# A change to a kernel

A Trainium2 kernel in Tile for eight cores. Each change is traced through the code before it is run; then its result is given, and at the end why.

## The inputs

From the reference program:

~~~python
kernel_name = 'mk_xattn_ffn_d1_seqx_r4_bf0003'
~~~

The reference program's inputs, by name, type and shape, before any split over the cores:

~~~text
x: bfloat16 [32, 112, 256]
ctx_768: bfloat16 [32, 375, 192]
L0_xattn_Wq: bfloat16 [256, 512]
L0_xattn_Wk: bfloat16 [192, 512]
L0_xattn_Wv: bfloat16 [192, 512]
L0_xattn_Wout: bfloat16 [512, 256]
L0_xattn_bout: bfloat16 [256]
L0_ffn_Wr: bfloat16 [256, 8]
L0_ffn_rb: bfloat16 [8]
L0_ffn_W1: bfloat16 [8, 256, 512]
L0_ffn_W2: bfloat16 [8, 512, 256]
L0_ffn_W3: bfloat16 [8, 256, 512]
L0_ffn_Ws1: bfloat16 [256, 512]
L0_ffn_Ws2: bfloat16 [512, 256]
L0_ffn_Ws3: bfloat16 [256, 512]
~~~

## The kernel

This version passes the check below.

~~~python
import concourse.bass as bass
import concourse.tile as tile
from concourse import mybir
from concourse import replica_groups as rg
from concourse import dve_ops
from concourse.masks import make_identity, make_upper_triangular
BF = mybir.dt.bfloat16
F32 = mybir.dt.float32
HF = mybir.dt.float16
ACT = mybir.ActivationFunctionType
ALU = mybir.AluOpType
AX = mybir.AxisListType
NB, T, D, S, C, H, DH = 4, 112, 256, 375, 192, 8, 64
J = 125
TOK = NB * T
E, HID = 8, 512
HT = 2 * T
BIG = 3.0e38
ETS = mybir.EngineType
GENG = [ETS.PE, ETS.Activation, ETS.DVE, ETS.Pool]
SHARD = ("core_a", "core_b", "hbm")
def input_shard_spec():
    return {"x": (SHARD, None, None), "ctx_768": (SHARD, None, None)}
def kernel(tc, ins, outs):
    nc = tc.nc
    x_in, ctx_in = ins["x"], ins["ctx_768"]
    out = outs[0]
    with tc.sbuf_pool(name="const", bufs=1) as cp, tc.sbuf_pool(name="work", bufs=3) as wp:
        x = cp.tile([T, NB, D], BF, name="x")
        ctx = cp.tile([J, NB, 3, C], BF, name="ctx")
        wq = cp.tile([128, 2, 512], BF, name="wq")
        wk = cp.tile([96, 2, 512], BF, name="wk")
        wv = cp.tile([96, 2, 512], BF, name="wv")
        wo = cp.tile([128, 4, D], BF, name="wo")
        cr = ctx_in[:, :, :].rearrange("b (p r) c -> p b r c", r=3)
        nc.sync.dma_start(out=ctx[:, 0:1], in_=cr[:, 0:1])
        nc.scalar.dma_start(out=x[:], in_=x_in[:, :, :].rearrange("b t d -> t b d"))
        nc.sync.dma_start(out=wk[:], in_=ins["L0_xattn_Wk"][:, :].rearrange("(k p) n -> p k n", p=96))
        nc.scalar.dma_start(out=wq[:], in_=ins["L0_xattn_Wq"][:, :].rearrange("(k p) n -> p k n", p=128))
        nc.sync.dma_start(out=wv[:], in_=ins["L0_xattn_Wv"][:, :].rearrange("(k p) n -> p k n", p=96))
        nc.sync.dma_start(out=ctx[:, 1:4], in_=cr[:, 1:4])
        nc.sync.dma_start(out=wo[:], in_=ins["L0_xattn_Wout"][:, :].rearrange("(k p) n -> p k n", p=128))
        ident = cp.tile([128, 128], BF, name="ident")
        w1 = cp.tile([128, 9, 2, HID], BF, name="w1")
        w3 = cp.tile([128, 9, 2, HID], BF, name="w3")
        w2 = cp.tile([128, 9, 4, D], BF, name="w2")
        nc.sync.dma_start(out=w1[:, 8], in_=ins["L0_ffn_Ws1"][:, :].rearrange("(k p) n -> p k n", p=128))
        nc.sync.dma_start(out=w3[:, 8], in_=ins["L0_ffn_Ws3"][:, :].rearrange("(k p) n -> p k n", p=128))
        nc.sync.dma_start(out=w2[:, 8], in_=ins["L0_ffn_Ws2"][:, :].rearrange("(k p) n -> p k n", p=128))
        for e in range(E):
            nc.sync.dma_start(out=w1[:, e], in_=ins["L0_ffn_W1"][e, :, :].rearrange("(k p) n -> p k n", p=128))
            nc.sync.dma_start(out=w3[:, e], in_=ins["L0_ffn_W3"][e, :, :].rearrange("(k p) n -> p k n", p=128))
            nc.sync.dma_start(out=w2[:, e], in_=ins["L0_ffn_W2"][e, :, :].rearrange("(k p) n -> p k n", p=128))
        idh = cp.tile([128, 128], HF, name="idh")
        mhalf = cp.tile([T, NB], F32, name="mhalf")
        qT = cp.tile([128, 4, TOK], HF, name="qT")
        kT = cp.tile([128, 4, NB, S], HF, name="kT")
        v = cp.tile([J, NB, 3, H, DH + 1], HF, name="v")
        ctxT = cp.tile([96, NB, 2, 3, J], BF, name="ctxT")
        xb = cp.tile([T, NB, D], F32, name="xb")
        oT = cp.tile([128, NB, 4, T], HF, name="oT")
        x1 = cp.tile([T, NB, D], F32, name="x1")
        xnT = cp.tile([128, 2, TOK], HF, name="xnT")
        x2T = cp.tile([128, 2, TOK], HF, name="x2T")
        mv = cp.tile([T, 2, NB, 2], F32, name="mv")
        rz = cp.tile([T, NB, 2, 4], F32, name="rz")
        rs = cp.tile([T, 2, NB], F32, name="rs")
        def ln_stats(src, i, b):
            st = wp.tile([T, 6], F32, name="bnst")
            nc.vector.bn_stats(out=st[:], in_=src)
            nc.vector.bn_aggr(out=mv[:, i, b, :], in_=st[:])
        def ln_rstd(i, lo, hi):
            nc.vector.tensor_scalar(out=rs[:, i, lo:hi], in0=mv[:, i, lo:hi, 1], scalar1=1e-5, scalar2=None, op0=ALU.add)
            nc.gpsimd.tensor_tensor(out=rs[:, i, lo:hi], in0=rs[:, i, lo:hi], in1=mhalf[:, 0:hi - lo], op=ALU.pow)
        def ln_apply(dst, src, i, b):
            nc.vector.tensor_scalar(out=dst, in0=src, scalar1=mv[:, i, b, 0:1], scalar2=rs[:, i, b:b + 1], op0=ALU.subtract, op1=ALU.mult)
        xn = cp.tile([T, NB, D], HF, name="xn")
        x2 = cp.tile([128, NB, D], HF, name="x2")
        yT = [cp.tile([128, 2, 704], BF, name=f"yT{i}") for i in range(2)]
        mine = cp.tile([T, NB, D], BF, name="mine")
        every = cp.tile([T, NB, 8, D], BF, name="every")
        orr = out[:, :, :].rearrange("(r b) t d -> t b r d", r=8)
        zz = cp.tile([128, 512], BF, name="zz")
        bout = cp.tile([T, D], BF, name="bout")
        rb = cp.tile([T, E], BF, name="rb")
        wr = cp.tile([128, 2, E], BF, name="wr")
        lt = cp.tile([T, T], BF, name="lt")
        ones = cp.tile([T, 128], BF, name="ones")
        iota1 = cp.tile([128, 256], BF, name="iota1")
        iota8 = cp.tile([T, E], F32, name="iota8")
        sidx = cp.tile([T, 4], F32, name="sidx")
        exs = [cp.tile([J, 3, 2, 4, 128], BF, name=f"ex{i}") for i in range(2)]
        class Half:
            pass
        ybuf = [cp.tile([128, 2, 256], BF, name=f"ye{i}") for i in range(3)]
        hs = []
        for i in range(2):
            q = Half()
            q.i, q.b0, q.t0 = i, 2 * i, i * HT
            q.rkm = cp.tile([128, 2, E], F32, name=f"rkm{i}")
            q.wf = cp.tile([128, 2, E], HF, name=f"wf{i}")
            hs.append(q)
        A, B = hs
        with tc.psum_pool(name="ps", bufs=2) as pp:
            def consts():
                nc.gpsimd.dma_start(out=bout[:], in_=ins["L0_xattn_bout"][:].unsqueeze(0).to_broadcast([T, D]))
                nc.gpsimd.dma_start(out=rb[:], in_=ins["L0_ffn_rb"][:].unsqueeze(0).to_broadcast([T, E]))
                nc.gpsimd.dma_start(out=wr[:], in_=ins["L0_ffn_Wr"][:, :].rearrange("(k p) n -> p k n", p=128))
                make_upper_triangular(nc, lt[:], val=1.0, diag=False)
                nc.gpsimd.memset(ones[:], 1.0)
                nc.gpsimd.iota(iota1[:], pattern=[[1, 256]], base=1, channel_multiplier=0, allow_small_or_imprecise_dtypes=True)
                nc.gpsimd.iota(iota8[:], pattern=[[1, E]], base=0, channel_multiplier=0, allow_small_or_imprecise_dtypes=True)
                nc.gpsimd.iota(sidx[:], pattern=[[T, 4]], base=0, channel_multiplier=1, allow_small_or_imprecise_dtypes=True)
                for t in exs:
                    nc.gpsimd.memset(t[:, :, :, :, T:128], 0.0)
                nc.gpsimd.memset(v[:, :, :, :, DH:DH + 1], 1.0)
                nc.gpsimd.memset(x2[96:128], 0.0)
                for t in ybuf:
                    nc.gpsimd.memset(t[:], 0.0)
                for q in hs:
                    nc.gpsimd.memset(q.rkm[:], 0.0)
                    nc.gpsimd.memset(q.wf[:], 0.0)
            def load_ctx(b, eng="v"):
                pt = pp.tile([96, 2, 3, 128], BF, name="mm")
                for r in range(3):
                    for k in range(2):
                        nc.tensor.transpose(pt[:, k, r, 0:J], ctx[:, b, r, k * 96:(k + 1) * 96], ident[:J, :J])
                (nc.scalar.copy if eng == "a" else nc.vector.tensor_copy)(out=ctxT[:, b], in_=pt[:, :, :, 0:J])
            def kproj(b, m, eng):
                pk = pp.tile([128, S], F32, name="mm")
                for k in range(2):
                    nc.tensor.matmul(pk[:], wk[:, k, m * 128:(m + 1) * 128], ctxT[:, b, k].rearrange("p r j -> p (r j)"), start=k == 0, stop=k == 1)
                if eng == "a":
                    nc.scalar.copy(out=kT[:, m, b, :], in_=pk[:])
                else:
                    nc.vector.tensor_copy(out=kT[:, m, b, :], in_=pk[:])
            def vproj(b, r, eng):
                pv = pp.tile([J, 512], F32, name="mm")
                for k in range(2):
                    nc.tensor.matmul(pv[:], ctxT[:, b, k, r, :], wv[:, k, :], start=k == 0, stop=k == 1)
                src = pv[:].rearrange("p (h d) -> p h d", h=H)
                if eng == "a":
                    nc.scalar.copy(out=v[:, b, r, :, 0:DH], in_=src)
                else:
                    nc.vector.tensor_copy(out=v[:, b, r, :, 0:DH], in_=src)
            def qtrans(h):
                pt = pp.tile([128, 2, HT], HF, name="mm")
                for b in range(2):
                    for k in range(2):
                        nc.tensor.transpose(pt[:, k, b * T:(b + 1) * T], xn[:, 2 * h + b, k * 128:(k + 1) * 128], idh[:T, :T])
                nc.vector.tensor_copy(out=xnT[:, :, h * HT:(h + 1) * HT], in_=pt[:])
            def qproj(h, m, eng):
                hs_ = slice(h * HT, (h + 1) * HT)
                pq = pp.tile([128, HT], F32, name="mm")
                for k in range(2):
                    nc.tensor.matmul(pq[:], wq[:, k, m * 128:(m + 1) * 128], xnT[:, k, hs_], start=k == 0, stop=k == 1)
                (nc.scalar.copy if eng == "a" else nc.vector.tensor_copy)(out=qT[:, m, hs_], in_=pq[:])
            def scores(b, r):
                ex = exs[b % 2]
                if 1:
                    s = pp.tile([J, 2, 512], F32, name="s")
                    for m in range(4):
                        for g in range(2):
                            nc.tensor.matmul(s[:, g, m * T:(m + 1) * T], kT[g * 64:(g + 1) * 64, m, b, r * J:(r + 1) * J],
                                             qT[g * 64:(g + 1) * 64, m, b * T:(b + 1) * T], start=True, stop=True)
                    nc.scalar.activation(out=ex[:, r, :, :, 0:T], in_=s[:, :, 0:4 * T].rearrange("p g (m t) -> p g m t", m=4), func=ACT.Exp, scale=0.125)
            def av(b):
                ex = exs[b % 2]
                po = pp.tile([128, 2, 4, 128], F32, name="po", bufs=1)
                for m in range(4):
                    for g in range(2):
                        for r in range(3):
                            nc.tensor.matmul(po[:, g, m, 0:DH + 1], ex[:, r, g, m, :], v[:, b, r, 2 * m + g, :], start=r == 0, stop=r == 2)
                pos_[b] = po
            def norm(b):
                po = pos_[b]
                nc.vector.reciprocal(out=rz[:, b], in_=po[0:T, :, :, DH])
                o = wp.tile([T, 4, 2, DH], HF, name="o", bufs=2)
                nc.vector.tensor_tensor(out=o[:].rearrange("p m g d -> p g m d"), in0=po[0:T, :, :, 0:DH],
                                        in1=rz[:, b].unsqueeze(3).to_broadcast([T, 2, 4, DH]), op=ALU.mult)
                os_[b] = o
            def otrans(b):
                pt = pp.tile([128, 4, T], HF, name="mm")
                for m in range(4):
                    nc.tensor.transpose(pt[:, m, :], os_[b][:, m].rearrange("p g d -> p (g d)"), idh[:T, :T])
                nc.vector.tensor_copy(out=oT[:, b], in_=pt[:])
            os_, pos_ = {}, {}
            def oproj(b):
                px = pp.tile([T, D], F32, name="mm")
                for m in range(4):
                    nc.tensor.matmul(px[:], oT[:, b, m, :], wo[:, m, :], start=m == 0, stop=m == 3)
                nc.vector.tensor_tensor(out=x1[:, b, :], in0=px[:], in1=xb[:, b, :], op=ALU.add)
            def stats2(b):
                ln_stats(x1[:, b, :], 1, b)
                ln_rstd(1, b, b + 1)
            def ln2(b):
                ln_apply(x2[0:T, b, :], x1[:, b, :], 1, b)
            def x2t(b, eng="v"):
                pt = pp.tile([128, 2, T], HF, name="mm")
                for k in range(2):
                    nc.tensor.transpose(pt[:, k, :], x2[0:T, b, k * 128:(k + 1) * 128], idh[:T, :T])
                (nc.scalar.copy if eng == "a" else nc.vector.tensor_copy)(out=x2T[:, :, b * T:(b + 1) * T], in_=pt[:])
            def ptile(shape, dt=F32):
                return pp.tile(shape, dt, name="mm")
            def safe1(q):
                z = rz[:, q.b0:q.b0 + 2].rearrange("p b g m -> p (b g m)")
                lo = wp.tile([T, 16], BF, name="lo", bufs=1)
                q.cok = wp.tile([T, 16], BF, name="cok", bufs=1)
                nc.vector.tensor_scalar(out=lo[:], in0=z, scalar1=1e-30, scalar2=None, op0=ALU.is_ge)
                nc.vector.scalar_tensor_tensor(out=q.cok[:], in0=z, scalar=1e20, in1=lo[:], op0=ALU.is_le, op1=ALU.mult)
            def safe2(q):
                pc = ptile([1, 16])
                nc.tensor.matmul(pc[:], ones[:, 0:1], q.cok[:], start=True, stop=True)
                q.cnt = wp.tile([1, 1], mybir.dt.int32, name="cnt")
                with nc.allow_low_precision(reason="a count up to 1792"):
                    nc.vector.tensor_reduce(out=q.cnt[:], in_=pc[:], axis=AX.X, op=ALU.add)
            def guard(q):
                _, vals = nc.values_load_multi_w_load_instructions(q.cnt[:], engines=GENG, min_val=0, max_val=16 * T,
                                                                   skip_runtime_bounds_check_because="a sum of 16 x 112 zeros and ones")
                with tc.If(vals[0] < 16 * T, preferred_fallthrough_block=False):
                    for b in (q.b0, q.b0 + 1):
                        exact(b)
                    if q.i:
                        w = wp.tile([1, 1], F32, name="f")
                        nc.scalar.activation(out=w[:], in_=x1[0:1, 0, 0:1], func=ACT.Silu)
            def exact(b):
                p, pn = (mine[:, 2 * i:2 * i + 2, :].rearrange("p b d -> p (b d)")[:, 0:S] for i in range(2))
                pT = yT[1][0:J, 0, 0:3 * T].rearrange("p (r t) -> p r t", r=3)
                of = yT[1][:, 1, 0:4 * T].rearrange("p (m t) -> p m t", m=4)
                for m in range(4):
                    for g in range(2):
                        gs = slice(g * 64, (g + 1) * 64)
                        ps = ptile([T, S])
                        nc.tensor.matmul(ps[:], qT[gs, m, b * T:(b + 1) * T], kT[gs, m, b, :], start=True, stop=True)
                        f = wp.tile([T, 4], F32, name="f")
                        nc.vector.tensor_reduce(out=f[:, 0:1], in_=ps[:], axis=AX.X, op=ALU.max)
                        nc.vector.tensor_scalar(out=f[:, 1:2], in0=f[:, 0:1], scalar1=-0.125, scalar2=None, op0=ALU.mult)
                        nc.scalar.activation(out=p, in_=ps[:], func=ACT.Exp, bias=f[:, 1:2], scale=0.125, accum_out=f[:, 2:3])
                        nc.vector.reciprocal(out=f[:, 3:4], in_=f[:, 2:3])
                        nc.vector.tensor_scalar(out=pn, in0=p, scalar1=f[:, 3:4], scalar2=None, op0=ALU.mult)
                        pt = ptile([J, 3, T], BF)
                        for r in range(3):
                            nc.tensor.transpose(pt[:, r], pn[:, r * J:(r + 1) * J], ident[:T, :T])
                        nc.scalar.copy(out=pT, in_=pt[:])
                        po = ptile([64, T])
                        for r in range(3):
                            nc.tensor.matmul(po[:], v[:, b, r, 2 * m + g, 0:DH], pT[:, r], start=r == 0, stop=r == 2)
                        nc.scalar.copy(out=of[gs, m], in_=po[:])
                px = ptile([T, D])
                for m in range(4):
                    nc.tensor.matmul(px[:], of[:, m], wo[:, m, :], start=m == 0, stop=m == 3)
                nc.vector.tensor_tensor(out=x1[:, b, :], in0=px[:], in1=xb[:, b, :], op=ALU.add)
                stats2(b)
                ln2(b)
                x2t(b)
            def route1(q):
                q.pl = ptile([T, 2, E])
                for b in range(2):
                    for k in range(2):
                        nc.tensor.matmul(q.pl[:, b, :], x2T[:, k, q.t0 + b * T:q.t0 + (b + 1) * T], wr[:, k, :], start=k == 0, stop=k == 1)
                sel = wp.tile([T, 2, E], F32, name="sel")
                lg = wp.tile([T, 2, E], F32, name="lg", bufs=1)
                yield
                nc.vector.scalar_tensor_tensor(out=sel[:], in0=q.pl[:], scalar=0.0625, in1=rb[:].unsqueeze(1).to_broadcast([T, 2, E]), op0=ALU.mult, op1=ALU.add)
                nc.scalar.copy(out=lg[:], in_=q.pl[:])
                mx = wp.tile([T, 2, 8], F32, name="mx")
                ix = wp.tile([T, 2, 8], mybir.dt.uint32, name="ix")
                yield
                for b in range(2):
                    nc.vector.max(out=mx[:, b], in_=sel[:, b])
                yield
                for b in range(2):
                    nc.vector.max_index(out=ix[:, b], in_max=mx[:, b], in_values=sel[:, b])
                yield
                idx = wp.tile([T, 2, 2], F32, name="idx")
                nc.vector.tensor_copy(out=idx[:].rearrange("p k b -> p b k"), in_=ix[:, :, 0:2])
                yield
                G = wp.tile([T, 2, 2, 2, E], BF, name="G")
                q.G = G
                i8 = iota8[:].unsqueeze(1).to_broadcast([T, 4, E])
                ib = idx[:].rearrange("p k b -> p (k b)").unsqueeze(2).to_broadcast([T, 4, E])
                for k in range(2):
                    i8 = iota8[:].unsqueeze(1).to_broadcast([T, 2, E])
                    ib = idx[:, k].unsqueeze(2).to_broadcast([T, 2, E])
                    nc.vector.tensor_tensor(out=G[:, k, 0], in0=i8, in1=ib, op=ALU.is_equal)
                    nc.vector.tensor_tensor(out=G[:, k, 1], in0=i8, in1=ib, op=ALU.is_gt)
                yield
                q.M = wp.tile([T, 2, 2, E], BF, name="M")
                nc.vector.tensor_tensor(out=q.M[:], in0=G[:, 0], in1=G[:, 1], op=ALU.add)
                q.df = wp.tile([T, 2, E], F32, name="df")
                t2 = wp.tile([T, 2, E], F32, name="t2")
                dl = q.dl = wp.tile([T, 2], F32, name="dl")
                nc.vector.tensor_tensor(out=q.df[:], in0=G[:, 0, 0], in1=G[:, 1, 0], op=ALU.subtract)
                yield
                nc.vector.tensor_tensor(out=t2[:], in0=q.df[:], in1=lg[:], op=ALU.mult)
                yield
                nc.vector.tensor_reduce(out=dl[:], in_=t2[:], axis=AX.X, op=ALU.add)
            def shapes(q, h):
                ns = q.ns
                if 1:
                    nc.tensor.move_shape(q.sp[h:h + 4], [[(1, n)] for n in ns[h:h + 4]])
                    nc.vector.move_shape(q.sv[h:h + 4], [[(1, n)] for n in ns[h:h + 4]])
                    nc.scalar.move_shape(q.sa[h:h + 4], [[(1, n), (256, 2)] for n in ns[h:h + 4]])
                    nc.scalar.move_shape(q.sb[h:h + 4], [[(1, n), (256, 4)] for n in ns[h:h + 4]])
                    nc.vector.move_shape(q.sw[h:h + 4], [[(1, n), (256, 2)] for n in ns[h:h + 4]])
            def route2(q):
                M = q.M
                rk = ptile([128, 4, 2 * E])
                q.rk = rk
                cn = rk[:, 2, :].rearrange("p (s e) -> p s e", s=2)
                for b in range(2):
                    nc.tensor.matmul(cn, ones[:], M[:, :, b, :], start=b == 0, stop=b == 1)
                nc.tensor.matmul(rk[0:T, 0, 0:E], lt[:], M[:, 0, 0, :], start=True, stop=True)
                nc.tensor.matmul(rk[0:T, 0, E:2 * E], lt[:], M[:, 0, 1, :], start=True, stop=False)
                nc.tensor.matmul(rk[0:T, 0, E:2 * E], ones[:, 0:T], M[:, 0, 0, :], start=False, stop=True)
                ci = wp.tile([1, 2, E], mybir.dt.int32, name="ci")
                nc.vector.tensor_scalar(out=ci[:, 0], in0=rk[0:1, 2, 0:E], scalar1=1.0, scalar2=None, op0=ALU.max)
                nc.vector.tensor_copy(out=ci[:, 1], in_=rk[0:1, 2, E:2 * E])
                q.ci = ci
                nc.vector.scalar_tensor_tensor(out=q.rkm[0:T], in0=rk[0:T, 0, :].rearrange("p (b e) -> p b e", b=2), scalar=1.0, in1=M[:, 0], op0=ALU.add, op1=ALU.mult)
                q.pos = wp.tile([T, 2, E], F32, name="pos")
                offc = wp.tile([T, E], F32, name="offc")
                nc.vector.tensor_copy(out=offc[:], in_=rk[0:T, 2, E:2 * E])
                nc.vector.tensor_tensor(out=q.pos[:], in0=rk[0:T, 0, :].rearrange("p (b e) -> p b e", b=2), in1=offc[:].unsqueeze(1).to_broadcast([T, 2, E]), op=ALU.add)
            def route3(q):
                q.th = wp.tile([T, 2], F32, name="th")
                nc.scalar.activation(out=q.th[:], in_=q.dl[:], func=ACT.Tanh, scale=0.03125)
                t2 = wp.tile([T, 2, E], F32, name="t2")
                nc.vector.tensor_tensor(out=t2[:], in0=q.df[:], in1=q.th[:].unsqueeze(2).to_broadcast([T, 2, E]), op=ALU.mult)
                nc.vector.tensor_tensor(out=q.wf[0:T], in0=t2[:], in1=q.M[:, 0], op=ALU.add)
            def late_regs(q):
                _, v4 = nc.values_load_multi_w_load_instructions(q.ci[:, 1, 4:8], engines=[ETS.DVE], min_val=0, max_val=2 * HT,
                                                                 skip_runtime_bounds_check_because="a prefix sum of counts of 448 slots")
                q.offv = {5: v4[1], 7: v4[3]}
            def regs(q):
                q.offv = {}
                ci = q.ci
                _, ns = nc.values_load_multi_w_load_instructions(ci[:, 0], engines=[ETS.PE, ETS.Activation, ETS.DVE], min_val=1, max_val=HT,
                                                                 skip_runtime_bounds_check_because="a count of tokens, at least 1")
                _, q.off = nc.values_load_multi_w_load_instructions(ci[:, 1], engines=[ETS.Pool], min_val=0, max_val=2 * HT,
                                                                   skip_runtime_bounds_check_because="a prefix sum of counts of 448 slots")
                s0 = q.i * E
                q.sp = [nc.tensor.shape_register(s0 + e) for e in range(E)]
                q.sa = [nc.scalar.shape_register(s0 + e) for e in range(E)]
                q.sb = [nc.scalar.shape_register(16 + s0 + e) for e in range(E)]
                q.sv = [nc.vector.shape_register(s0 + e) for e in range(E)]
                q.sw = [nc.vector.shape_register(16 + s0 + e) for e in range(E)]
                q.ns = ns
            def places(q):
                pk = wp.tile([T, 2, 2, E], F32, name="pk")
                for k in range(2):
                    nc.vector.tensor_tensor(out=pk[:, k], in0=q.G[:, k, 0], in1=q.pos[:], op=ALU.mult)
                pkr = wp.tile([T, 4], F32, name="pkr")
                nc.vector.tensor_reduce(out=pkr[:], in_=pk[:].rearrange("p k b e -> p (k b) e"), axis=AX.X, op=ALU.add)
                pkh = wp.tile([T, 4], HF, name="pkh")
                nc.vector.tensor_copy(out=pkh[:], in_=pkr[:])
                yield
                pr = ptile([128, 4, T])
                for j in range(4):
                    nc.tensor.matmul(pr[:, j], pkh[:, j:j + 1].to_broadcast([T, 128]), idh[0:T, 0:T], start=True, stop=True)
                prs = wp.tile([T, 2, HT], HF, name="prs", bufs=1)
                nc.scalar.copy(out=prs[:].rearrange("p k t -> p (k t)"), in_=pr[0:T].rearrange("p j t -> p (j t)"))
                yield
                eq = wp.tile([T, 2, 4, HT], HF, name="eq", bufs=1)
                q.PT = wp.tile([T, 4, HT], HF, name="PT", bufs=2)
                for c in range(4):
                    for k in range(2):
                        nc.vector.tensor_scalar(out=eq[:, k, c], in0=prs[:, k], scalar1=sidx[:, c:c + 1], scalar2=None, op0=ALU.is_equal)
                    (nc.vector if q.i else nc.gpsimd).tensor_tensor(out=q.PT[:, c], in0=eq[:, 0, c], in1=eq[:, 1, c], op=ALU.add)
                    yield
            def shared_up(q, pr, defer=False):
                if pr == 0:
                    q.hTs = wp.tile([128, 4, 256], BF, name="hTs", bufs=2)
                hT = q.hTs
                if 1:
                    pt = pp.tile([128, 2, 2, 256], F32, name="s")
                    for i, w in ((0, w3), (1, w1)):
                        for j in range(2):
                            m = pr * 2 + j
                            for k in range(2):
                                nc.tensor.matmul(pt[:, i, j, 0:HT], w[:, 8, k, m * 128:(m + 1) * 128], x2T[:, k, q.t0:q.t0 + HT], start=k == 0, stop=k == 1)
                    sl = wp.tile([128, 2, 256], BF, name="sl")
                    nc.scalar.activation(out=sl[:, :, 0:HT], in_=pt[:, 0, :, 0:HT], func=ACT.Silu)
                    mul = lambda: nc.vector.tensor_tensor(out=hT[:, pr * 2:pr * 2 + 2, 0:HT], in0=pt[:, 1, :, 0:HT], in1=sl[:, :, 0:HT], op=ALU.mult)
                    return mul if defer else mul()
            def shared_down(q, b):
                hT = q.hTs
                if 1:
                    py = ptile([T, D])
                    for m in range(4):
                        nc.tensor.matmul(py[:], hT[:, m, b * T:(b + 1) * T], w2[:, 8, m, :], start=m == 0, stop=m == 3)
                    nc.vector.tensor_tensor(out=x1[:, q.b0 + b, :], in0=py[:], in1=x1[:, q.b0 + b, :], op=ALU.add)
            st = {}
            def pick(q, e):
                sv = q.sv[e]
                P = wp.tile([128, 2, 256], BF, name="P", bufs=4)
                st[q.i, e] = P
                for b in range(2):
                    nc.vector.tensor_scalar(out=P[:, b, 0:HT].shape_from_register(sv), in0=iota1[:, 0:HT].shape_from_register(sv),
                                            scalar1=q.rkm[:, b, e:e + 1], scalar2=None, op0=ALU.is_equal)
            def gather(q, e):
                sp, sa3 = q.sp[e], q.sb[e]
                P = st[q.i, e]
                g = pp.tile([128, 4, 256], F32, name="po", bufs=1)
                for c in range(2):
                    for b in range(2):
                        nc.tensor.matmul(g[:, c, 0:HT].shape_from_register(sp), x2[:, q.b0 + b, c * 128:(c + 1) * 128], P[:, b, 0:HT].shape_from_register(sp),
                                         start=b == 0, stop=b == 1)
                for i in range(2):
                    for b in range(2):
                        nc.tensor.matmul(g[:, 2 + i, 0:HT].shape_from_register(sp), q.wf[:, b, e:e + 1].to_broadcast([128, 128]), P[:, b, 0:HT].shape_from_register(sp),
                                         start=b == 0, stop=b == 1)
                xg = wp.tile([128, 4, 256], BF, name="xg", bufs=5)
                nc.scalar.activation(out=xg[:, :, 0:HT].shape_from_register(sa3), in_=g[:, :, 0:HT].shape_from_register(sa3), func=ACT.Copy)
                st[q.i, e] = [xg, None]
            def up(q, e, pr):
                sp, sa, sw = q.sp[e], q.sa[e], q.sw[e]
                xg = st[q.i, e][0]
                if pr == 0:
                    st[q.i, e][1] = wp.tile([128, 4, 256], BF, name="hT", bufs=4)
                hT = st[q.i, e][1]
                pt = pp.tile([128, 2, 2, 256], F32, name="s")
                for i, w in ((0, w3), (1, w1)):
                    for j in range(2):
                        m = pr * 2 + j
                        for k in range(2):
                            nc.tensor.matmul(pt[:, i, j, 0:HT].shape_from_register(sp), w[:, e, k, m * 128:(m + 1) * 128],
                                             xg[:, k, 0:HT].shape_from_register(sp), start=k == 0, stop=k == 1)
                sl = wp.tile([128, 2, 256], BF, name="sl")
                nc.scalar.activation(out=sl[:, :, 0:HT].shape_from_register(sa), in_=pt[:, 0, :, 0:HT].shape_from_register(sa), func=ACT.Silu)
                nc.vector.custom_op(dve_ops.TENSOR_MUL_SAT, out=hT[:, pr * 2:pr * 2 + 2, 0:HT].shape_from_register(sw), in0=pt[:, 1, :, 0:HT].shape_from_register(sw),
                                    in1=sl[:, :, 0:HT].shape_from_register(sw), s0=BIG, s1=-BIG)
            def down(q, e):
                sp, sv = q.sp[e], q.sv[e]
                xg, hT = st.pop((q.i, e))
                y = ptile([128, 2, 256])
                for c in range(2):
                    for m in range(4):
                        nc.tensor.matmul(y[:, c, 0:HT].shape_from_register(sp), w2[:, e, m, c * 128:(c + 1) * 128], hT[:, m, 0:HT].shape_from_register(sp),
                                         start=m == 0, stop=m == 3)
                ye = ybuf[(q.i * E + e) % len(ybuf)]
                nc.vector.custom_op(dve_ops.TENSOR_MUL_SAT, out=ye[:, :, 0:HT].shape_from_register(q.sw[e]), in0=y[:, :, 0:HT].shape_from_register(q.sw[e]),
                                    in1=xg[:, 2:4, 0:HT].shape_from_register(q.sw[e]), s0=BIG, s1=-BIG)
                if e in q.offv:
                    nc.vector.tensor_copy(out=yT[q.i][:, :, bass.ds(q.offv[e], HT)], in_=ye[:, :, 0:HT])
                else:
                    nc.gpsimd.tensor_copy(out=yT[q.i][:, :, bass.ds(q.off[e], HT)], in_=ye[:, :, 0:HT])
            def combine(q, cc):
                ys = wp.tile([T, 4, D], BF, name="ys", bufs=1)
                for h in range(2):
                    pt = ptile([T, 2, D], BF)
                    for c in range(2):
                        for k in range(2):
                            nc.tensor.transpose(pt[:, c, k * 128:(k + 1) * 128], yT[q.i][:, k, (2 * h + c) * T:(2 * h + c + 1) * T], ident[:])
                    if h == 0:
                        nc.scalar.copy(out=ys[:, 0:2], in_=pt[:])
                    else:
                        nc.vector.tensor_copy(out=ys[:, 2:4], in_=pt[:])
                yield
                for b in range(2):
                    py = ptile([T, D])
                    for c in range(4):
                        nc.tensor.matmul(py[:], q.PT[:, c, b * T:(b + 1) * T], ys[:, c, :], start=c == 0, stop=c == 3)
                    bb = q.b0 + b
                    nc.vector.scalar_tensor_tensor(out=mine[:, bb], in0=py[:], scalar=0.5, in1=x1[:, bb, :], op0=ALU.mult, op1=ALU.add)
                    yield
            def send(cc, bs):
                for arm in tc.SwitchCoreId([ETS.Pool, ETS.SP]):
                    rank = arm.logical % 8
                    pas = [rg.PhysicalAddress.from_phys(rg.logical_to_physical_core_id(arm.logical - rank + r, arm.node_id_4), node_id=arm.node_id_4) for r in range(8)]
                    masks = [rg.get_dma_mask_from_physical(p.phys, pas[0].phys) for p in pas]
                    for b in bs:
                        cc.remote_dma(every[:, b, rank], mine[:, b], remote_sem=cc.sems[b], pid=pas[0].pnc, routing_id=pas[0].rid, dma_engine_mask=masks[rank])
                    if rank == 0:
                        for b in bs:
                            cc.wait_inc(cc.sems[b], sum(bin(m).count("1") for m in masks), acquire=[every[:, b]])
                            nc.sync.dma_start(out=orr[:, b], in_=every[:, b])
            def warm(n, cols=512, tag="mm"):
                pd = pp.tile([128, 1024] if tag == "s" else [128, 512], F32, name=tag)
                for _ in range(n):
                    nc.tensor.matmul(pd[:, 0:cols], zz[:, 0:128], zz[:, 0:cols], start=True, stop=True)
            def attention():
                make_identity(nc, ident[:])
                nc.gpsimd.memset(mhalf[:], -0.5)
                nc.vector.memset(zz[:], 0.0)
                nc.vector.tensor_copy(out=idh[:], in_=ident[:])
                warm(5)
                load_ctx(0)
                warm(2)
                for b in range(2):
                    ln_stats(x[:, b, :], 0, b)
                ln_rstd(0, 0, 2)
                for b in range(2, NB):
                    ln_stats(x[:, b, :], 0, b)
                ln_rstd(0, 2, NB)
                for b in range(2):
                    ln_apply(xn[:, b, :], x[:, b, :], 0, b)
                consts()
                for m in range(4):
                    kproj(0, m, "a")
                    warm(1, tag="s")
                vproj(0, 0, "a")
                qtrans(0)
                vproj(0, 1, "a")
                warm(1, tag="s")
                for m in range(4):
                    qproj(0, m, "a" if m % 2 else "v")
                for b in range(2, NB):
                    ln_apply(xn[:, b, :], x[:, b, :], 0, b)
                load_ctx(1)
                nc.gpsimd.tensor_tensor(out=xb[:], in0=x[:], in1=bout[:].unsqueeze(1).to_broadcast([T, NB, D]), op=ALU.add)
                scores(0, 0)
                scores(0, 1)
                ra = route1(A)
                def ra1(k):
                    for _ in range(k):
                        next(ra, None)
                for b in range(3):
                    kproj(b + 1, 0, "v")
                    if b:
                        ln2(b - 1)
                    kproj(b + 1, 1, "a")
                    if b == 0:
                        scores(0, 2)
                        vproj(0, 2, "a")
                    kproj(b + 1, 2, "v")
                    if b:
                        av(b)
                        norm(b)
                    kproj(b + 1, 3, "a")
                    if b:
                        x2t(b - 1, "a")
                    if b == 2:
                        warm(2, tag="s")
                        guard(A)
                        ra1(1)
                        warm(2, tag="s")
                    if b < 2:
                        load_ctx(b + 2)
                    if b == 0:
                        qtrans(1)
                        av(0)
                        norm(0)
                    scores(b + 1, 0)
                    vproj(b + 1, 0, "v")
                    if b == 2:
                        ra1(4)
                    if b == 1:
                        safe1(A)
                    if b == 0:
                        qproj(1, 0, "v")
                        qproj(1, 1, "v")
                    otrans(b)
                    scores(b + 1, 1)
                    vproj(b + 1, 1, "a")
                    if b == 2:
                        ra1(2)
                    oproj(b)
                    if b == 0:
                        qproj(1, 2, "v")
                        qproj(1, 3, "v")
                    stats2(b)
                    if b == 1:
                        safe2(A)
                    if b == 2:
                        ra1(9)
                        route2(A)
                    scores(b + 1, 2)
                    vproj(b + 1, 2, "a")
            def ffn(cc):
                rb_ = route1(B)
                def rb1(k):
                    for _ in range(k):
                        next(rb_, None)
                ln2(2)
                av(3)
                norm(3)
                route3(A)
                tw = wp.tile([1, 1], F32, name="f")
                nc.scalar.activation(out=tw[:], in_=x1[0:1, 0, 0:1], func=ACT.Silu)
                regs(A)
                shapes(A, 0)
                x2t(2, "a")
                mul0 = shared_up(A, 0, True)
                pick(A, 0)
                otrans(3)
                mul0()
                gather(A, 0)
                mul1 = shared_up(A, 1, True)
                oproj(3)
                stats2(3)
                pick(A, 1)
                mul1()
                gather(A, 1)
                safe1(B)
                ln2(3)
                shapes(A, 4)
                items = [(A, 0), (A, 1), (B, -1)] + [(A, e) for e in range(2, E)] + [(B, e) for e in range(E)]
                n = len(items)
                pa, pb, ca, cb = places(A), places(B), combine(A, cc), combine(B, cc)
                def go_up(i, pr):
                    if i < n:
                        q, e = items[i]
                        shared_up(q, pr) if e < 0 else up(q, e, pr)
                def go_pick(i):
                    if i < n and items[i][1] >= 0:
                        pick(*items[i])
                def go_gather(i):
                    if i < n and items[i][1] >= 0:
                        gather(*items[i])
                def go_down(i):
                    if i >= 0:
                        q, e = items[i]
                        if e < 0:
                            shared_down(q, 0)
                            shared_down(q, 1)
                        else:
                            down(q, e)
                def nx(g, k=1):
                    return lambda: [next(g, None) for _ in range(k)]
                mid = {2: [nx(rb_, 2)], 3: [nx(rb_, 2)]}
                pre = {0: [lambda: x2t(3, "a"), lambda: safe2(B)], 2: [nx(rb_, 2)], 3: [nx(rb_, 9)],
                       4: [nx(pa)], 5: [nx(pa)], 6: [nx(pa)], 7: [nx(pa)], 8: [nx(pa), lambda: shapes(B, 4)], 9: [nx(pa), nx(pb)], 10: [nx(pb)], 11: [nx(pb)],
                       12: [nx(pb)], 13: [nx(pb)], 14: [nx(pb)]}
                post = {0: [lambda: shared_down(A, 0)], 1: [lambda: guard(B), nx(rb_)], 2: [lambda: shared_down(A, 1)], 4: [lambda: route3(B), lambda: route2(B)],
                        5: [lambda: regs(B), lambda: shapes(B, 0)],
                        12: [nx(ca)], 13: [nx(ca)], 14: [nx(ca), lambda: late_regs(B)], 15: [lambda: send(cc, (0, 1))]}
                def run(table, i):
                    for f in table.get(i, ()):
                        f()
                for i in range(n + 2):
                    go_up(i, 0)
                    go_pick(i + 3)
                    run(mid, i)
                    go_up(i, 1)
                    go_gather(i + 2)
                    run(pre, i)
                    go_down(i - 2)
                    if i >= 15:
                        warm(1)
                    run(post, i)
                warm(3)
                for _ in cb:
                    pass
            with tc.collective(replica_groups=[list(range(8))], shared_outs=[every[:]], sems=NB) as cc:
                with tc.manual_schedule(engines={ETS.PE, ETS.Activation, ETS.DVE, ETS.Pool}):
                    attention()
                    ffn(cc)
                send(cc, (2, 3))
~~~

## The check

Each version is built for the chip and then run in the instruction-level simulator with its race detector on. The run must end, and the outputs must be finite and agree with the reference within bounds. A version can fail by a data race, a semaphore race, a deadlock, NaN or inf, wrong values, a read of memory that it has not written, or a refusal by the build. The simulator fills memory that was never written with NaN and refuses most reads of bytes that still belong to an earlier tile. Tile gives a tile its slot at its first write; tiles of one tag take their slots in the order in which the code first writes them, while other ready work may be reordered; a deadlock over slots is found when the kernel is built.

## Change 1, to the kernel above

~~~diff
--- before.py
+++ after.py
@@ -99,6 +99,12 @@
             q.i, q.b0, q.t0 = i, 2 * i, i * HT
             q.rkm = cp.tile([128, 2, E], F32, name=f"rkm{i}")
             q.wf = cp.tile([128, 2, E], HF, name=f"wf{i}")
+            q.ns, q.offv = {}, {}
+            q.sp = [nc.tensor.shape_register(i * E + e) for e in range(E)]
+            q.sa = [nc.scalar.shape_register(i * E + e) for e in range(E)]
+            q.sb = [nc.scalar.shape_register(16 + i * E + e) for e in range(E)]
+            q.sv = [nc.vector.shape_register(i * E + e) for e in range(E)]
+            q.sw = [nc.vector.shape_register(16 + i * E + e) for e in range(E)]
             hs.append(q)
         A, B = hs
         with tc.psum_pool(name="ps", bufs=2) as pp:
@@ -295,14 +301,6 @@
                 nc.vector.tensor_tensor(out=t2[:], in0=q.df[:], in1=lg[:], op=ALU.mult)
                 yield
                 nc.vector.tensor_reduce(out=dl[:], in_=t2[:], axis=AX.X, op=ALU.add)
-            def shapes(q, h):
-                ns = q.ns
-                if 1:
-                    nc.tensor.move_shape(q.sp[h:h + 4], [[(1, n)] for n in ns[h:h + 4]])
-                    nc.vector.move_shape(q.sv[h:h + 4], [[(1, n)] for n in ns[h:h + 4]])
-                    nc.scalar.move_shape(q.sa[h:h + 4], [[(1, n), (256, 2)] for n in ns[h:h + 4]])
-                    nc.scalar.move_shape(q.sb[h:h + 4], [[(1, n), (256, 4)] for n in ns[h:h + 4]])
-                    nc.vector.move_shape(q.sw[h:h + 4], [[(1, n), (256, 2)] for n in ns[h:h + 4]])
             def route2(q):
                 M = q.M
                 rk = ptile([128, 4, 2 * E])
@@ -332,20 +330,25 @@
                 _, v4 = nc.values_load_multi_w_load_instructions(q.ci[:, 1, 4:8], engines=[ETS.DVE], min_val=0, max_val=2 * HT,
                                                                  skip_runtime_bounds_check_because="a prefix sum of counts of 448 slots")
                 q.offv = {5: v4[1], 7: v4[3]}
-            def regs(q):
-                q.offv = {}
-                ci = q.ci
-                _, ns = nc.values_load_multi_w_load_instructions(ci[:, 0], engines=[ETS.PE, ETS.Activation, ETS.DVE], min_val=1, max_val=HT,
-                                                                 skip_runtime_bounds_check_because="a count of tokens, at least 1")
-                _, q.off = nc.values_load_multi_w_load_instructions(ci[:, 1], engines=[ETS.Pool], min_val=0, max_val=2 * HT,
-                                                                   skip_runtime_bounds_check_because="a prefix sum of counts of 448 slots")
-                s0 = q.i * E
-                q.sp = [nc.tensor.shape_register(s0 + e) for e in range(E)]
-                q.sa = [nc.scalar.shape_register(s0 + e) for e in range(E)]
-                q.sb = [nc.scalar.shape_register(16 + s0 + e) for e in range(E)]
-                q.sv = [nc.vector.shape_register(s0 + e) for e in range(E)]
-                q.sw = [nc.vector.shape_register(16 + s0 + e) for e in range(E)]
-                q.ns = ns
+            def regs(q, engs):
+                why = "a count of tokens, at least 1, or a prefix sum of counts of 448 slots"
+                for e in engs:
+                    if e == ETS.Pool:
+                        _, q.off = nc.values_load_multi_w_load_instructions(q.ci[:, 1], engines=[e], min_val=0, max_val=2 * HT, skip_runtime_bounds_check_because=why)
+                    else:
+                        _, q.ns[e] = nc.values_load_multi_w_load_instructions(q.ci[:, 0], engines=[e], min_val=1, max_val=HT, skip_runtime_bounds_check_because=why)
+            def shapes(q, h, engs):
+                r = slice(h, h + 4)
+                for e in engs:
+                    ns = q.ns[e][r]
+                    if e == ETS.PE:
+                        nc.tensor.move_shape(q.sp[r], [[(1, n)] for n in ns])
+                    elif e == ETS.DVE:
+                        nc.vector.move_shape(q.sv[r], [[(1, n)] for n in ns])
+                        nc.vector.move_shape(q.sw[r], [[(1, n), (256, 2)] for n in ns])
+                    else:
+                        nc.scalar.move_shape(q.sa[r], [[(1, n), (256, 2)] for n in ns])
+                        nc.scalar.move_shape(q.sb[r], [[(1, n), (256, 4)] for n in ns])
             def places(q):
                 pk = wp.tile([T, 2, 2, E], F32, name="pk")
                 for k in range(2):
@@ -366,7 +369,7 @@
                 for c in range(4):
                     for k in range(2):
                         nc.vector.tensor_scalar(out=eq[:, k, c], in0=prs[:, k], scalar1=sidx[:, c:c + 1], scalar2=None, op0=ALU.is_equal)
-                    (nc.vector if q.i else nc.gpsimd).tensor_tensor(out=q.PT[:, c], in0=eq[:, 0, c], in1=eq[:, 1, c], op=ALU.add)
+                    (nc.vector if q.i and c > 1 else nc.gpsimd).tensor_tensor(out=q.PT[:, c], in0=eq[:, 0, c], in1=eq[:, 1, c], op=ALU.add)
                     yield
             def shared_up(q, pr, defer=False):
                 if pr == 0:
@@ -456,7 +459,7 @@
                         nc.scalar.copy(out=ys[:, 0:2], in_=pt[:])
                     else:
                         nc.vector.tensor_copy(out=ys[:, 2:4], in_=pt[:])
-                yield
+                    yield
                 for b in range(2):
                     py = ptile([T, D])
                     for c in range(4):
@@ -573,29 +576,32 @@
                     for _ in range(k):
                         next(rb_, None)
                 ln2(2)
+                tw = wp.tile([1, 1], F32, name="f")
+                nc.scalar.activation(out=tw[:], in_=x1[0:1, 0, 0:1], func=ACT.Silu)
+                regs(A, [ETS.DVE, ETS.Activation, ETS.Pool])
+                shapes(A, 0, [ETS.DVE, ETS.Activation])
                 av(3)
                 norm(3)
                 route3(A)
-                tw = wp.tile([1, 1], F32, name="f")
-                nc.scalar.activation(out=tw[:], in_=x1[0:1, 0, 0:1], func=ACT.Silu)
-                regs(A)
-                shapes(A, 0)
                 x2t(2, "a")
+                pick(A, 0)
                 mul0 = shared_up(A, 0, True)
-                pick(A, 0)
                 otrans(3)
+                regs(A, [ETS.PE])
+                shapes(A, 0, [ETS.PE])
                 mul0()
                 gather(A, 0)
+                pick(A, 1)
+                oproj(3)
                 mul1 = shared_up(A, 1, True)
-                oproj(3)
                 stats2(3)
-                pick(A, 1)
+                gather(A, 1)
                 mul1()
-                gather(A, 1)
                 safe1(B)
                 ln2(3)
-                shapes(A, 4)
-                items = [(A, 0), (A, 1), (B, -1)] + [(A, e) for e in range(2, E)] + [(B, e) for e in range(E)]
+                pick(A, 2)
+                shapes(A, 4, [ETS.DVE, ETS.Activation, ETS.PE])
+                items = [(A, 0), (A, 1), (A, 2), (B, -1)] + [(A, e) for e in range(3, E)] + [(B, e) for e in range(E)]
                 n = len(items)
                 pa, pb, ca, cb = places(A), places(B), combine(A, cc), combine(B, cc)
                 def go_up(i, pr):
@@ -618,13 +624,14 @@
                             down(q, e)
                 def nx(g, k=1):
                     return lambda: [next(g, None) for _ in range(k)]
-                mid = {2: [nx(rb_, 2)], 3: [nx(rb_, 2)]}
-                pre = {0: [lambda: x2t(3, "a"), lambda: safe2(B)], 2: [nx(rb_, 2)], 3: [nx(rb_, 9)],
-                       4: [nx(pa)], 5: [nx(pa)], 6: [nx(pa)], 7: [nx(pa)], 8: [nx(pa), lambda: shapes(B, 4)], 9: [nx(pa), nx(pb)], 10: [nx(pb)], 11: [nx(pb)],
+                AL = [ETS.DVE, ETS.Activation, ETS.PE]
+                mid = {2: [nx(rb_, 3)], 3: [nx(rb_, 9)]}
+                pre = {0: [lambda: x2t(3, "a"), lambda: safe2(B)], 2: [nx(rb_, 3)],
+                       5: [nx(pa)], 6: [nx(pa)], 7: [nx(pa)], 8: [nx(pa), lambda: shapes(B, 4, AL)], 9: [nx(pa), nx(pb)], 10: [nx(pb)], 11: [nx(pb)],
                        12: [nx(pb)], 13: [nx(pb)], 14: [nx(pb)]}
-                post = {0: [lambda: shared_down(A, 0)], 1: [lambda: guard(B), nx(rb_)], 2: [lambda: shared_down(A, 1)], 4: [lambda: route3(B), lambda: route2(B)],
-                        5: [lambda: regs(B), lambda: shapes(B, 0)],
-                        12: [nx(ca)], 13: [nx(ca)], 14: [nx(ca), lambda: late_regs(B)], 15: [lambda: send(cc, (0, 1))]}
+                post = {0: [lambda: shared_down(A, 0)], 1: [lambda: guard(B)], 3: [lambda: route3(B), lambda: route2(B)], 4: [lambda: shared_down(A, 1)],
+                        5: [lambda: regs(B, AL + [ETS.Pool]), lambda: shapes(B, 0, AL)],
+                        11: [nx(ca)], 12: [nx(ca)], 13: [nx(ca)], 14: [nx(ca), lambda: late_regs(B)], 15: [nx(ca), lambda: send(cc, (0, 1))]}
                 def run(table, i):
                     for f in table.get(i, ()):
                         f()
~~~

### Trace

1. The hunks in order.
- Half setup: shape registers, `q.ns` and `q.offv` are made before the PSUM pool opens.
- The old `shapes` goes. `regs` and `shapes` return with an engine list; they read `q.ci` and write registers.
- `places`: for B, `PT[:, 0]` and `PT[:, 1]` move to the gpsimd queue.
- `combine`: the `yield` moves inside the `h` loop.
- `ffn` head: the Silu preload, `regs(A)`, picks, gathers and muls are reordered. Tags include "f", "P", "s", "po", "mm", "sl", "xg".
- `items`: `(B, -1)` moves from index 2 to index 3.
- Tables `mid`, `pre`, `post`: the generator steps of `rb_`, `pa`, `ca` and the places of `shared_down(A, 1)`, `route2(B)` and `route3(B)` change.

2. Registers. Is every number the same as before? Old `s0 = q.i * E` gives 0 and 8, and the new `i * E` gives 0 and 8; `sb` and `sw` add 16 in both. `q.ns[e]` is filled by `regs` before `shapes` reads it: A gets DVE and Activation, then PE after `otrans(3)`. The first PE user is `gather(A, 0)`, after `shapes(A, 0, [ETS.PE])`. The first DVE user is `pick(A, 0)`, after the DVE shapes. `gather` on ScalarE uses `q.sb`, set with Activation. `q.ci` comes from `route2(A)`, inside `attention`. This closes.

3. Half four to seven. `shapes(A, 4, ...)` precedes the loop, and `pick(A, 2)` before it uses only register 2, of the first half. For B the items sit at index 9 + e. `regs(B)` runs in `post[5]`; `pick(B, 0)` is item 9, at i = 6. `shapes(B, 4, AL)` runs in `pre[8]`; `pick(B, 4)` is item 13, at i = 10. `late_regs(B)` in `post[14]` fills `offv`; `down(B, 5)` is item 14, at i = 16. Closed.

4. `places` on gpsimd. `eq` and `PT` are SBUF tiles in fp16, so GpSimd may take them in this add, as it already does for A; the rule that bars it from PSUM does not concern them.

5. Head order. Does `gather(A, 1)` before `mul1()` deadlock over slots? `mul1` holds an "s" slot, and the gather takes "po" with `bufs=1`, whose previous user `gather(A, 0)` is drained by its own activation. No "s" or "sl" allocation lies between `shared_up(A, 1, True)` and `mul1()`. `norm(3)` has read the `av(3)` "po" before `gather(A, 0)`. Nothing waits in a ring.

6. Pipeline depth. `len(items)` is 3 + 1 + 5 + 8 = 17, as 2 + 1 + 6 + 8 was. `gather` for `(A, 2)` is `go_gather(2)` at i = 0, with its P from the new `pick(A, 2)`; `go_pick(3)` skips the shared item. At i the live `xg` tiles are at most items i−2 to i+2, five, against `bufs=5`. P holds at most 3 of 4 slots before the loop. Closed.

7. `route1(B)`. Its body has eight yields, so nine `next` calls finish it. The new table gives 3 in `mid[2]`, 3 in `pre[2]`, 9 in `mid[3]`: 15. All of it precedes `route2(B)` and `route3(B)` in `post[3]`, and `guard(B)` in `post[1]` precedes its first step. `q.pl` is read in the same call of three steps. `shared_down(A, 1)` in `post[4]` uses A's `hTs`, one of two slots, and B's holds the other. Closed.

8. `combine(A)`. It now has four yields: h = 0, h = 1, b = 0, b = 1. `post` steps it at 11, 12, 13, 14, 15. `down(A, 7)` is item 8, at i = 10, so `yT[0]` is complete before step 11. The b = 0 product runs at 13 and the b = 1 product at 14, both before `send(cc, (0, 1))` at 15. Its other operand is `q.PT[:, c, ...]` for `c in range(4)`; who writes all four?

9. `places(A)` step count. The yields come after `pkh` (1), after `prs` (2), and after each of c = 0, 1, 2, 3 (3 to 6). Hence c = 3 is issued by the sixth `next`. The old `pre` has `nx(pa)` at 4, 5, 6, 7, 8, 9: six. The new `pre` reads `2: [nx(rb_, 3)],` followed by `5: [nx(pa)], 6: [nx(pa)], 7: [nx(pa)], 8: [nx(pa), ...], 9: [nx(pa), nx(pb)]`: five. By hand: i = 5 `pkh`; i = 6 `prs`; i = 7 c = 0; i = 8 c = 1; i = 9 c = 2. Key 4 is gone.

10. Does any other line advance `pa`? `pa` appears only at its creation and in `pre`; `mid` and `post` hold `rb_` and `ca`. After the loop only `cb` is drained, by `for _ in cb`. So for A, `eq[:, 0, 3]`, `eq[:, 1, 3]` and `PT[:, 3]` are never issued. `places(B)` has steps at 9 to 14, six, and completes.

11. What the bytes hold. `PT` has `bufs=2`, and its only two tiles are A's and B's, so A's slot has no earlier PT tile. Nothing memsets it. A's tile gets its slot at the c = 0 write, and columns of c = 3, 224 fp16 values per partition, stay unwritten. In `post[13]`, `nc.tensor.matmul(py[:], q.PT[:, c, b * T:(b + 1) * T], ys[:, c, :], ...)` at c = 3 takes cols 672 to 783 of the tile as the stationary operand; at b = 1, 784 to 895. This read occurs on every core and every schedule, whatever the routing. If it were let through, the NaN fill would pass into `py`, then `mine[:, 0]` and `mine[:, 1]`, then the output.

12. Weighing. Registers, slots, the route and combine schedules and the engine legality close. The one fault is the missing sixth step of `places(A)`: a certain read of `PT[:, 3]`, which no instruction writes. The forecast names the unwritten read itself as the first failure, with NaN in the output as its consequence if the read is not caught by itself.

Verdict before the run: it reads memory that it has not written, or goes out of bounds (chance of passing: 3 in 100).

### Result

The version read memory that it had not written, or went out of bounds.

~~~text
concourse.bass_interp.WorkerFailure: Worker process crashed during simulation: 1 (exit code 1), 2 (exit code 1), 3 (exit code 1), 4 (exit code 1), 5 (exit code 1), 6 (exit code 1), 7 (exit code 1), 8 (exit code 1)
Worker 1 raised RuntimeError: Attempt to read data for sbuf tensor PT_2199 (id: 191) accessed memory that's uninitialized
(The other workers' errors are in this exception's `raised`, and on stderr.)
~~~

## Trying a fix

Steps 9 to 11 found this fault. The sbuf tensor PT_2199 that all eight workers name is A's `PT`; its quarter `PT[:, 3]` needs a sixth `nx(pa)`, and `pre` holds five. Putting key 4 back supplies it; `pb` and `ca` have enough steps.

~~~diff
--- before.py
+++ after.py
@@ -628,5 +628,5 @@
                 mid = {2: [nx(rb_, 3)], 3: [nx(rb_, 9)]}
                 pre = {0: [lambda: x2t(3, "a"), lambda: safe2(B)], 2: [nx(rb_, 3)],
-                       5: [nx(pa)], 6: [nx(pa)], 7: [nx(pa)], 8: [nx(pa), lambda: shapes(B, 4, AL)], 9: [nx(pa), nx(pb)], 10: [nx(pb)], 11: [nx(pb)],
+                       4: [nx(pa)], 5: [nx(pa)], 6: [nx(pa)], 7: [nx(pa)], 8: [nx(pa), lambda: shapes(B, 4, AL)], 9: [nx(pa), nx(pb)], 10: [nx(pb)], 11: [nx(pb)],
                        12: [nx(pb)], 13: [nx(pb)], 14: [nx(pb)]}
                 post = {0: [lambda: shared_down(A, 0)], 1: [lambda: guard(B)], 3: [lambda: route3(B), lambda: route2(B)], 4: [lambda: shared_down(A, 1)],
~~~

Six steps at 4 to 9 write all four quarters of A's `PT` before the products at 13 and 14. A's last reads of `prs` and `eq`, each with `bufs=1`, precede B's writes at 10 and 11. `route2(B)` now comes before the first step, but `pos` and `G` have three slots for two halves. The remaining risk is a fault elsewhere in the reordered schedule that this read hid. Chance of passing: 88 in 100.

The patched version passed the check.

The run confirms that a sixth `nx(pa)` ends the unwritten read; the patched version was not run on a chip. The patch cures the fault, but gives up the later start of `places(A)` at key 5. `9: [nx(pa, 2), nx(pb)]` should also serve, by the code. The try says "that all eight workers name", but the print gives a tensor name for worker 1 alone; for the other seven it gives exit codes.

## Why change 1 failed

The rule that decides the case is that unwritten memory may as a rule not be read; it comes from the check. Before the change, keys 4 to 9 of `pre` gave `places(A)` its six steps ahead of `combine(A)`, and that table alone protected the read, since only `cb` is drained after the loop. The build sees nothing wrong in a generator left unfinished.

A chip would likely give wrong values (not run): the code makes `PT[:, 3]` the selector of slots 336 to 447, so leftover bytes would be multiplied into `mine`.

The trace in hindsight. The forecast was right, and by the real cause. Step 9 decided it, by counting six yields against five `nx(pa)`; step 10 showed that nothing else advances `pa`, and step 11 that no earlier write covers the bytes. These three hold. The result confirms an unwritten read of a `PT` tile; that the first reader is the b = 0 matmul stays likely, as the message names no instruction. The patched version leaves the rest of the change as it was and passes, so the register, slot and engine arguments of steps 2 to 8 met no objection in the simulator.

To carry over. When a change re-times a generator stepped from a table, count its yields against every `next` that reaches it, and check that the step writing the last slice is issued before the code that reads all slices.
